# A change to a kernel

A Trainium2 kernel in raw Bass. Each change is traced through the code before it is run; then its result is given, and at the end why.

## The inputs

From the reference program:

~~~python
kernel_name = 'mk_decoder_preln_d2_seqx_r8_8fcdd1'
~~~

The reference program's inputs, by name, type and shape:

~~~text
x: float32 [2, 256, 512]
ctx_4096: float32 [2, 512, 512]
L0_xattn_x1_scale: float32 [1]
L0_xattn_x1_zp: float32 [1]
L0_xattn_x2_scale: float32 [1]
L0_xattn_x2_zp: float32 [1]
L0_ffn_w_gate: float32 [1376, 512]
L0_ffn_w_up: float32 [1376, 512]
L0_ffn_w_down: float32 [512, 1376]
L1_attn_freqs_cos: float32 [1, 64]
L1_attn_freqs_sin: float32 [1, 64]
L1_attn_wq: float32 [4096, 512]
L1_attn_wk: float32 [1024, 512]
L1_attn_wv: float32 [1024, 512]
L1_attn_wo: float32 [512, 4096]
L1_attn_k_cache: float32 [128, 32, 8, 128]
L1_attn_v_cache: float32 [128, 32, 8, 128]
L1_attn_block_idx: int32 [16]
L1_xattn_Wq: float32 [1536, 512]
L1_xattn_Wk: float32 [384, 512]
L1_xattn_Wv: float32 [384, 512]
L1_xattn_Wo: float32 [512, 1536]
L1_ffn_gate_w: float32 [512, 8]
L1_ffn_expert_w: float32 [8, 512, 512]
~~~

## The kernel

This version passes the check below. Parts that the changes do not touch are left out, as marked.

~~~python
from contextlib import ExitStack
import numpy as np
import concourse.bass as bass
from concourse import mybir
F32, BF16, U32, I32 = mybir.dt.float32, mybir.dt.bfloat16, mybir.dt.uint32, mybir.dt.int32
U16 = mybir.dt.uint16
F8, FR = mybir.dt.float8e4, mybir.dt.float32r
ALU, ACT, AX = mybir.AluOpType, mybir.ActivationFunctionType, mybir.AxisListType
P = 128
B, S, D = 2, 256, 512
TOK = B * S
RT = TOK // P
KT = D // P
CTX = 512
TOPK = int(np.log(D))
LAGS = TOPK - 1
HALF = D // 2 + 1
MX = 32
INTER = 1376
IT = -(-INTER // P)
IP = IT * P
ROUND = 1.5 * 2.0 ** 23
EXPONENT = 0x7F800000
EXPONENT16 = 0x7F80
TINY = 2.0 ** -100
# ... lines 26 to 30 left out
KK = KEYS // P
# ... lines 32 to 49 left out
def decoder_kernel(nc, x, ctx, ctx_t, qscale, wgu, wd, dft, idft, nyq, freqs, wq1, wk1, wv1, wo1,
                   kcache, vcache, block_idx, wq2, wk2, wv2, wo2, gate_w, expert_w, out):
    es = ExitStack()
    with es:
# ... lines 54 to 57 left out
        X = sb("X", [P, RT, D])
        h_base = nc.sbuf_base
        H = sb("H", [P, RT, D])
# ... lines 61 to 64 left out
        identf = sb("identf", [P, P])
# ... lines 66 to 69 left out
        stats = sb("stats", [P, RT, 6])
        mean_var = sb("mean_var", [P, RT, 2])
        neg_mean = sb("neg_mean", [P, RT])
        parts2 = sb("parts2", [P, RT, D // 64])
        var_eps = sb("var_eps", [P, RT])
        rstd = sb("rstd", [P, RT])
# ... lines 76 to 79 left out
        dzs = sb("dzs", [P, 2])
        dconst = sb("dconst", [P, 1])
        rowsum = sb("rowsum", [P, RT])
# ... lines 83 to 93 left out
        blkinv = sb("blkinv", [P, IP // MX])
        blkscale = sb("blkscale", [P, IP // MX])
# ... lines 96 to 125 left out
        KNH = parts_at("KNH", base2 + 16384, 2048).rearrange("p (g t) -> p g t", g=KV1)
# ... lines 127 to 134 left out
        G = [at(offset, LAGS * D).rearrange("p (i f) -> p i f", i=LAGS) for offset in (23808, 38144, 0, 11520)]
        DG = [at(34048, 1024), at(21760, 512)]
        KC = at(0, 4096).rearrange("p (b g t) -> p b g t", b=NSEL, g=KV1)
        KN = at(16384, 2048).rearrange("p (g t) -> p g t", g=KV1)
# ... lines 139 to 153 left out
        idle = EV0[:, 0, CTX // P:KK, :].rearrange("p k c -> p (k c)")
# ... lines 155 to 175 left out
        HQ = at(65536, 2048, BF16).rearrange("p (r f) -> p r f", r=RT)
        IQT = at(69632, IP, BF16).rearrange("p (k t) -> p k t", k=IT)
        H8 = at(72448, D, F8)
        HQ_COPY = at(42240, 2048, BF16).rearrange("p (r f) -> p r f", r=RT)
        WGU = at(106688, KT * 2 * IP, BF16).rearrange("p (k c) -> p k c", k=KT)
        WD = at(106688 + KT * 2 * IP * 2, IT * D, BF16).rearrange("p (k o) -> p k o", k=IT)
        WQ = at(86016, 2048).rearrange("p (j k c) -> p j k c", j=GH, k=KT)
        WO = at(94208, 2048).rearrange("p (j o) -> p j o", j=GH)
        QTH = parts_at("QTH", base + 102400, 2048).rearrange("p (j t) -> p j t", j=GH)
# ... lines 185 to 203 left out
        QT = at(133120, 2048).rearrange("p (j t) -> p j t", j=GH)
        KCL = parts_at("KCL", base, 4096).rearrange("p (b g t) -> p b g t", b=NSEL, g=KV1)
        KNL = parts_at("KNL", base + 16384, 2048).rearrange("p (g t) -> p g t", g=KV1)
# ... lines 207 to 209 left out
        QTL = parts_at("QTL", base + 133120, 2048).rearrange("p (j t) -> p j t", j=GH)
        HTL = parts_at("HTL", h_base, 2048).rearrange("p (k t) -> p k t", k=KT)
        OTL = parts_at("OTL", ht_base, 2048).rearrange("p (j t) -> p j t", j=GH)
        PS = es.enter_context(nc.psum_tensor("PS", [P, 8, 512], F32))
        def bank(n):
            return PS[:, n, :]
# ... lines 216 to 224 left out
        names = """x_in qs_in dft_in freqs_in gw_in bidx_in ctxn_in ctxt_in ew_in wx_in0 wx_in1 wx_in2 wx_in3 kc_in vc_in
            wq_rounded cn_scaled cn_clipped
            vn_out0 vn_out1 vr_in v_hi v_ready pt_hi w2_in w2_hi w2_ready
            ek_in spilled kch_ready kcl_ready w_hi w_ready ht_hi ht_lo q_raw q_hi ot_hi exw_hi exw_ready
            wkv_in wo_in exw_in0 exw_in1 h2_out out_done
# ... lines 230 to 236 stand in the diff
            ot_half ot_half_hi ot_half_ev q_moved ot_moved q_psum q_cos q_ready vn_psum vn_ev
            sc_ready nmax_ready exp_done rsum_ready pn_ready pt_psum pt_out1 pt_out0 ot_psum ot_ev
            y_psum y_added
            lg_psum lg_diff lg_exp me_psum me_added""".split()
        s = {n: sem(n) for n in names}
# ... lines 242 to 248 left out
        NCH = IT
        CHUNKS = [2 * D] * NCH + [IP] * (D // P)
        CONTEXT_AT = {0: (0,), 2: (1, 2), 3: (3,), 4: (4,), 5: (5,), 6: (6,), 7: (7,), 13: (8, 9)}
        CONTEXT_LATE = ((10, 11, 12), (13, 14, 15))
        TAPS_AT = {9: 0, 10: 1, 11: 2, 12: 3}
        KPAIRS = KV1 // 2
        def weight_chunk(c):
            return WX[c % 4][:, 0:CHUNKS[c]]
        def chunk_blocks(c):
            return (2, D // MX) if c < NCH else (1, IP // MX)
        def interleaved(ap, c):
            t, _ = chunk_blocks(c)
            return ap.rearrange("p (t e b) -> p t e b", t=t, e=MX)
        def tops(c):
            n, (t, _) = CHUNKS[c], chunk_blocks(c)
            half, quarter = (top_scratch[int(c >= NCH)][:, a:b] for a, b in ((0, n // 2), (n // 2, 3 * n // 4)))
            return [ap.rearrange("p (t e b) -> p t e b", t=t, e=MX >> i + 1) for i, ap in enumerate((half, quarter))]
# ... lines 266 to 268 left out
        def repeated(ap, c):
            t, b = chunk_blocks(c)
            return of_blocks(ap, c).unsqueeze(2).broadcast_to([P, t, MX, b])
# ... lines 272 to 291 left out
        def blocks(ap, n):
            return ap.rearrange("p (b e) -> p b e", e=MX)
        def spread(ap, nb):
            return ap[:, 0:nb].unsqueeze(2).broadcast_to([P, nb, MX])
        block = es.enter_context(nc.Block())
        @block.sync
        def _(sp):
            def load_chunk(c):
                if c >= 4:
                    sp.wait_ge(s["wq_rounded"], c - 3)
                dst = weight_chunk(c)
                if c < NCH:
                    src = wgu[c * 2 * P:(c + 1) * 2 * P, :].rearrange("(t p) f -> p t f", p=P)
                    dst = dst.rearrange("p (t f) -> p t f", t=2)
                else:
                    src = wd[(c - NCH) * P:(c - NCH + 1) * P, :]
                sp.dma_start(dst, src).then_inc(s[f"wx_in{c % 4}"], 16)
            load_chunk(0)
            sp.dma_start(X[:], x.rearrange("(r p) f -> p r f", p=P)).then_inc(s["x_in"], 16)
# ... lines 311 to 322 left out
            sp.wait_ge(s["h_ready"], RT)
# ... lines 324 to 326 left out
            for n in range(1, 4):
                load_chunk(n + 1)
                sp.wait_ge(s["cn_used"], n)
# ... lines 330 to 424 left out
            sp.wait_ge(s["b_psum"], RT)
# ... lines 426 to 438 left out
            sp.wait_ge(s["down_used"], RT)
# ... lines 440 to 459 left out
            for r in range(RT):
                sp.wait_ge(s["me_added"], RT * (NEXP - 1) + r + 1)
                sp.dma_start(out[r * P:(r + 1) * P, :], X[:, r, :]).then_inc(s["out_done"], 16)
            sp.wait_ge(s["out_done"], 16 * RT)
        @block.gpsimd
        def _(pool):
            pool.memset(identf[:], 0.0).then_inc(s["pool_chain"], 1)
# ... lines 467 to 479 left out
            def layer_norm(stage, halves=range(2)):
                if stage < 3:
                    pool.wait_ge(s["ln_var"], stage + 1)
                    pool.tensor_tensor(rstd[:], var_eps[:], minus_half[:], ALU.pow).then_inc(s["ln_rstd"], 1)
                    return
                for half in halves:
                    rows = slice(2 * half, 2 * half + 2)
                    pool.wait_ge(s["ln_var"], norm_steps(stage) + half + 1)
                    pool.tensor_tensor(rstd[:, rows], var_eps[:, rows], minus_half[:, rows], ALU.pow)\
                        .then_inc(s["ln_rstd"], 1)
            layer_norm(0)
            def context_quantised(n):
# ... lines 492 to 495 left out
                pool.tensor_scalar(CQ[:, n // 2, (n % 2) * 2:(n % 2) * 2 + 2, :], CN, qconst[:, 0:1], qconst[:, 1:2],
                                   ALU.mult, ALU.add).then_inc(s["cn_used"], 1)
# ... lines 498 to 502 left out
            pool.wait_ge(s["qs_ready"], 1)
# ... lines 504 to 521 left out
            def attention(first, groups, hd):
                def group(g, gg, first_group=False, last=False):
                    for u in range(UNITS):
                        pool.wait_ge(s["rsum_ready"], UNITS * gg + u + 1)
                        pool.tensor_tensor(PR[:, u % 4, :], PR[:, u % 4, :],
                                           rsum[:, u % 4:u % 4 + 1].broadcast_to([P, KEYS]),
                                           ALU.mult).then_inc(s["pn_ready"], 1)
# ... lines 529 to 561 left out
        def _(act):
            def transposed(i):
                c0 = S if i == 1 else 0
                for k in (0, 2):
                    act.wait_ge(s["ht_psum"], KT * i + k + 1)
                    act.activation(HT[:, k, c0:TOK], bank(k)[:, c0:TOK], ACT.Copy).then_inc(s["ht_act"], 1)
                if i:
                    for k in range(KT):
# ... lines 570 to 572 left out
                        act.activation(fr(HTH[:, k, :]), HT[:, k, :], ACT.Copy).then_inc(s["ht_hi"], 1)
            def squared(stage):
                act.wait_ge(s["ln_mean"], stage + 1)
# ... lines 576 to 578 left out
            def weight_hi(raw, hi, heads=1):
                act.activation(fr(hi), raw, ACT.Copy).then_inc(s["w_hi"], heads)
            def context_step(n):
                act.wait_ge(s["ectx_psum"], n + 1)
                b, m = divmod(n, 8)
                if m < 4:
                    o, i = EK0[:, m, b, 0:CTX], bank(6 + n % 2)[0:HD2, :]
                else:
                    o, i = EV0[:, b, m - 4, :], bank(6 + n % 2)[:, 0:KV2 * HD2]
                act.activation(o, i, ACT.Copy).then_inc(s["ectx_ev"], 1)
            def weight_step(w):
# ... lines 590 to 594 left out
                else:
                    d, part = divmod(w - NCH, 2)
                    k0, k1 = (0, 8) if part == 0 else (8, IT)
                    act.activation(WD[:, k0:k1, d * P:(d + 1) * P],
                                   bankb(4 + w % 2)[:, 0:(k1 - k0) * P].rearrange("p (k c) -> p k c", c=P),
                                   ACT.Copy).then_inc(s["wt_ev"], 1)
            def tap_diagonals(r):
                if r == 0:
                    act.wait_ge(s["tapw_ready"], 1)
                    act.wait_ge(s["ident"], 1)
                    act.wait_ge(s["cn_used"], 4)
# ... lines 606 to 619 left out
            def context_clipped(n):
                act.wait_ge(s["cn_scaled"], n + 1)
                act.activation(CN, CN, ACT.Identity, bias=qconst[:, 2:3]).then_inc(s["act_chain"], 1)
                act.wait_ge(s["act_chain"], 2 * n + 1)
                act.activation(CN, CN, ACT.Relu, bias=qconst[:, 3:4], scale=-1.0).then_inc(s["act_chain"], 1)
                act.wait_ge(s["act_chain"], 2 * n + 2)
                act.activation(CN, CN, ACT.Relu, bias=qconst[:, 4:5], scale=-1.0).then_inc(s["cn_clipped"], 1)
# ... lines 627 to 635 left out
            for c in range(len(CHUNKS)):
# ... lines 637 to 640 left out
                for n in CONTEXT_AT.get(c, ()):
                    context_step(n)
# ... lines 643 to 651 left out
            act.wait_ge(s["dzs_ready"], 1)
            for b in range(B):
                act.wait_ge(s["csum_psum"], b + 1)
                act.activation(CSD[:, b, :], bank(4 + b), ACT.Copy, scale=dzs[:, 0:1]).then_inc(s["csum_used"], 1)
            for n in CONTEXT_LATE[0]:
                context_step(n)
            def quantised_out(r, bk, psum, ready):
                act.wait_ge(s[psum], r + 1)
# ... lines 660 to 671 stand in the diff
                if r >= 2:
                    act.wait_ge(s["sg_free"], r - 1)
                act.activation(SG[r % 2], PS[:, 0:3, :].rearrange("p a n -> p (a n)")[:, 0:IP], ACT.Silu)\
                   .then_inc(s["tanh_ready"], 1)
            def inner_transposed(r, part):
                k0, k1 = ((0, 8), (8, IT))[part]
                act.wait_ge(s["iqt_psum"], 2 * r + part + 1)
                act.activation(IQT[:, k0:k1, :],
                               bankb(6)[:, 0:(k1 - k0) * P].rearrange("p (k c) -> p k c", c=P),
                               ACT.Copy).then_inc(s["iqt_ready"], 1)
# ... lines 682 to 684 left out
            for r in range(1, RT):
                if r == RT - 1:
                    gate_tanh(1)
                quantised_out(r, 6 + r % 2, "hqt_psum", "hqt_ready")
            def new_values_out1(n):
                act.wait_ge(s["vn_psum"], n + 1)
                if n >= 2:
# ... lines 692 to 702 stand in the diff
                if r + 2 < RT:
                    gate_tanh(r + 2)
                elif r == RT - 1:
                    new_values_out1(2)
                inner_transposed(r, 1)
                if r == 0:
                    act.wait_ge(s["spilled"], 32)
                    act.wait_ge(s["kc_in"], 16 * NSEL)
                for b in ((0,), (4,), (8, 12), ())[r]:
# ... lines 712 to 717 stand in the diff
            def rope_cos(n, table):
                act.wait_ge(s["q_psum"], n + 1)
                act.wait_ge(s["q_raw"], n)
                act.activation(QTMP, bank(B_MISC), ACT.Copy, scale=table[:, 0:1]).then_inc(s["q_cos"], 1)
            def attention(first, groups, rotated, hd, new_values_out, prepare):
                tiles = PK if first else GH
                q_out, q_hi, v_out = (Q_OUT2, Q_HI2, V_OUT2) if first else (Q_OUT, Q_HI, V_OUT)
                def queries_out(G, j):
# ... lines 726 to 728 left out
                    else:
# ... lines 730 to 732 left out
                        act.activation(QT[:, j, :], bank(B_MISC), ACT.Copy,
                                       scale=float(hd) ** -0.5).then_inc(s["q_raw"], heads_done(first, j))
                def queries_hi(G, j):
                    act.wait_ge(s["q_raw"], KPAIRS + GH * G + j + 1)
                    act.activation(fr(QTH[:, j, :]), QT[:, j, :], ACT.Copy).then_inc(s["q_hi"], heads_done(first, j))
                def head_out(G, j):
                    act.wait_ge(s["ot_psum"], GH * G + j + 1)
                    act.activation(fr(OTH[0:hd, j, :]), bank(B_OT)[0:hd, :], ACT.Copy).then_inc(s["ot_hi"], 1)
                def exps(U, slot, pair):
                    act.wait_ge(s["nmax_ready"], U + 1)
                    act.activation(PR[:, slot, :], SC[pair][:, 0:KEYS], ACT.Exp, bias=nmax[:, slot:slot + 1],
                                   accum_out=psum_exp[:, slot:slot + 1]).then_inc(s["exp_done"], 1)
                def group(g, tail, last):
                    for u in range(UNITS):
# ... lines 747 to 754 left out
                        for half in range(2):
                            act.wait_ge(s["pt_psum"], 2 * U + half + 1)
                            act.activation(fr(PTH[:, (u // 4) % 2, 3 * half:3 * half + 3, u % 4 * P:(u % 4 + 1) * P]),
                                           bank(B_PT[half])[:, 0:3 * P].rearrange("p (k c) -> p k c", k=3),
                                           ACT.Copy).then_inc(s["pt_hi"], 1)
# ... lines 760 to 771 left out
                        if not first and u == (2 if tail else 4):
                            act.wait_ge(s["vr_in"], 16 * (g + 1))
                            act.activation(fr(VSH), VS1, ACT.Copy).then_inc(s["v_hi"], 1)
                        if first and u == (3 if tail else 4):
                            for i, (a, b) in enumerate(V2_PIECES):
                                act.wait_ge(s["vr_in"], 16 * KV1 + 48 * (g - KV1) + 16 * 3)
                                act.activation(fr(VH2[:, a:b, :]), VR2[i], ACT.Copy).then_inc(s["v_hi"], 1)
# ... lines 779 to 805 left out
            for n in range(KPAIRS + GH):
# ... lines 807 to 809 left out
                act.activation(QTMP, bank(4 + n % 4), ACT.Copy,
                               scale=(rope_k if n < KPAIRS else rope_q)[:, 0:1]).then_inc(s["q_cos"], 1)
            def second_weights_hi():
# ... lines 813 to 816 left out
                act.activation(fr(WK2H), WK2, ACT.Copy).then_inc(s["w2_hi"], 1)
# ... lines 818 to 820 left out
            for h in range(KV2):
                act.activation(fr(EKH[:, h, :, 0:CTX]), EK[:, h, :, 0:CTX], ACT.Copy).then_inc(s["kch_ready"], 1)
            act.activation(fr(WV2H), WV2, ACT.Copy).then_inc(s["w2_hi"], 1)
            transposed(2)
            for n in range(KV2):
                act.wait_ge(s["vn_psum"], 4 + n + 1)
                act.activation(EK[:, n, :, CTX:KEYS], bank(n)[0:HD2, :].rearrange("p (b t) -> p b t", b=B),
                               ACT.Copy).then_inc(s["vn_ev"], 1)
# ... lines 829 to 836 left out
            def first_experts_hi():
                for e in range(2):
                    act.wait_ge(s[f"exw_in{e}"], 16)
                    act.activation(fr(EXWH[:, e]), EXW[:, e], ACT.Copy).then_inc(s["exw_hi"], 1)
# ... lines 841 to 844 left out
            def expert_hi(i, e):
                act.wait_ge(s[f"exw_in{e}"], 16 * (i + 1))
                act.activation(fr(EXWH[:, e]), EXW[:, e], ACT.Copy).then_inc(s["exw_hi"], 1)
# ... lines 848 to 851 left out
        def _(dve):
            chain = [0]
            def step(ins):
                chain[0] += 1
                ins.then_inc(s["dve_chain"], 1)
                dve.wait_ge(s["dve_chain"], chain[0])
            def layer_norm(stage, first=None, second=None):
                if stage < 3:
                    def summed(out):
                        step(dve.tensor_reduce(parts2[:], parts.rearrange("p r (b e) -> p r b e", e=8),
                                               AX.X, ALU.add))
                        step(dve.tensor_reduce(out, parts2[:], AX.X, ALU.add))
                    for r in range(RT):
                        ins = dve.tensor_reduce(parts[:, r, :], X[:, r, :].rearrange("p (b e) -> p b e", e=8),
                                                AX.X, ALU.add)
                    step(ins)
                    summed(mean_var[:, :, 0])
                    dve.tensor_scalar(neg_mean[:], mean_var[:, :, 0], -1.0 / D, None, ALU.mult)\
                       .then_inc(s["ln_mean"], 1)
                    step(dve.tensor_scalar(mean_var[:, :, 0], mean_var[:, :, 0], 1.0 / D, None, ALU.mult))
                    if first:
                        first()
                    for r in range(RT):
                        dve.wait_ge(s["ln_squared"], RT * stage + r + 1)
                        ins = dve.tensor_reduce(parts[:, r, :], H[:, r, :].rearrange("p (b e) -> p b e", e=8),
                                                AX.X, ALU.add)
                    step(ins)
                    summed(var_eps[:])
                    dve.tensor_scalar(var_eps[:], var_eps[:], 1.0 / D, 1e-5, ALU.mult, ALU.add)\
                       .then_inc(s["ln_var"], 1)
# ... lines 882 to 896 stand in the diff
                        ins = dve.bn_aggr(mean_var[:, i, :], stats[:, i, :])
                    step(ins)
                    dve.tensor_scalar(var_eps[:, r - 1:r + 1], mean_var[:, r - 1:r + 1, 1], 1e-5, None, ALU.add)\
                       .then_inc(s["ln_var"], 1)
# ... lines 901 to 910 left out
            def block_scale(src, nb, down):
                step(dve.tensor_reduce(blkamax[:, 0:nb], src, AX.X, ALU.max, apply_absolute_value=True))
                a = blkamax[:, 0:nb].bitcast(U32)
                step(dve.tensor_scalar(a, a, EXPONENT, None, ALU.bitwise_and))
                step(dve.tensor_scalar(blkscale[:, 0:nb], blkamax[:, 0:nb], TINY, down, ALU.max, ALU.mult))
                step(dve.reciprocal(blkinv[:, 0:nb], blkscale[:, 0:nb]))
            def weight_exponents(c):
                dve.wait_ge(s[f"wx_in{c % 4}"], 16 * (c // 4 + 1))
                halves = weight_chunk(c).bitcast(U16).rearrange("p (n h) -> p n h", h=2)
                dve.tensor_scalar(weight_magic(c).bitcast(U16), halves[:, :, 1], EXPONENT16, None, ALU.bitwise_and)\
                   .then_inc(s["wexp_ready"], 1)
            def weight_shifted(c):
                w = weight_chunk(c)
                dve.wait_ge(s["magic_ready"], c + 1)
                dve.scalar_tensor_tensor(w, weight_magic(c), ROUND / 2, w, ALU.mult, ALU.subtract)\
                   .then_inc(s["wx_shifted"], 1)
            def weight_top(c):
# ... lines 928 to 930 left out
                dve.tensor_reduce(of_blocks(block_top[c % 2], c), tops(c)[1].rearrange("p t e b -> p t b e"),
                                  AX.X, ALU.max).then_inc(s["amax_ready"], 1)
            def weight_halves(c, i):
                src = tops(c)[0] if i else interleaved(weight_magic(c), c)
                n = MX >> i + 1
# ... lines 936 to 941 left out
            def weight_rounded(c):
# ... lines 943 to 945 left out
                dve.scalar_tensor_tensor(WQ8[:, c % 2, 0:CHUNKS[c]], weight_magic(c), ROUND / 2, weight_chunk(c),
                                         ALU.mult, ALU.subtract).then_inc(s["wq_rounded"], 1)
            def weight_least(c):
                dve.wait_ge(s["amax_ready"], c + 1)
                dve.tensor_scalar(of_blocks(block_step[c % 2], c), of_blocks(block_top[c % 2], c), 0.25, None, ALU.mult)\
# ... lines 951 to 964 left out
            def weight_step(c, begun=False):
# ... lines 966 to 978 left out
                    weight_top(c + 1)
                weight_capped(c, 1)
                if ahead:
                    weight_least(c + 1)
# ... lines 983 to 996 stand in the diff
                else:
                    q8 = q8.rearrange("p (e b) -> p e b", e=MX)
# ... lines 999 to 1005 stand in the diff
            weight_top(0)
            weight_least(0)
            weight_grid(0)
            dve.wait_ge(s["x_in"], 16)
            layer_norm(0, lambda: weight_shifted(0), lambda: weight_rounded(0))
            dve.wait_ge(s["qs_in"], 16)
            dve.reciprocal(inv_s[:], qs[:].rearrange("p (i c) -> p c i", c=2)[:, 0, :]).then_inc(s["qs_ready"], 1)
            transposed(0)
            def quantised_constants():
                step(dve.tensor_tensor(s12[:], qs[:, 0:1], qs[:, 2:3], ALU.mult))
                step(dve.tensor_scalar(dz[:], qs[:].rearrange("p (i c) -> p c i", c=2)[:, 1, :], -1.0, 128.0,
                                       ALU.mult, ALU.add))
                step(dve.tensor_scalar(dzs[:], dz[:], s12[:, 0:1], None, ALU.mult))
                dve.tensor_scalar(dconst[:], dzs[:, 0:1], dz[:, 1:2], float(D), ALU.mult, ALU.mult)\
                   .then_inc(s["dzs_ready"], 1)
                dve.wait_ge(s["dzs_ready"], 1)
            def rope_constants():
# ... lines 1023 to 1025 left out
                step(dve.tensor_scalar(rope_k[64:128, 1:2], cs[64:128, 1:2], -1.0, None, ALU.mult))
                step(dve.tensor_scalar(rope_q[:], rope_k[:], float(HD1) ** -0.5, None, ALU.mult))
# ... lines 1028 to 1033 left out
            for i in range(2):
                dve.tensor_tensor(SQ[:, i, :], SQ[:, i, :], SQ[:, i + 2, :], ALU.add).then_inc(s["power_ready"], 1)
# ... lines 1036 to 1047 left out
            step(dve.tensor_scalar(rowbase[:], rowbase[:], 2.0 * D, None, ALU.mult))
            dve.tensor_tensor(tapoff[:], top_at[:, :, 0:LAGS],
                              rowbase[:].unsqueeze(2).broadcast_to([P, RT, LAGS]), ALU.add)\
               .then_inc(s["off_ready"], 1)
            step(dve.tensor_reduce(tapm[:], tapv[:], AX.X, ALU.max))
            dve.tensor_tensor(tapv[:], tapv[:], tapm[:].unsqueeze(2).broadcast_to([P, RT, TOPK]), ALU.subtract)\
# ... lines 1054 to 1056 left out
            step(dve.tensor_reduce(tapm[:], tapw[:], AX.X, ALU.add))
            step(dve.reciprocal(tapm[:], tapm[:]))
            dve.tensor_tensor(tapw[:], tapw[:], tapm[:].unsqueeze(2).broadcast_to([P, RT, TOPK]), ALU.mult)\
# ... lines 1060 to 1062 left out
            for r in range(RT):
                dve.wait_ge(s["tap_psum"], r + 1)
                dve.tensor_tensor(X[:, r, :], X[:, r, :], bank(r), ALU.add).then_inc(s["tap_added"], 1)
            dve.wait_ge(s["tap_added"], RT)
            layer_norm(1, quantised_constants, rope_constants)
            dve.wait_ge(s["h_ready"], 2 * RT)
            for r in range(RT):
                h = H[:, r, :]
                step(dve.tensor_scalar(h, h, inv_s[:, 0:1], qs[:, 1:2], ALU.mult, ALU.add))
# ... lines 1072 to 1081 stand in the diff
                dve.scalar_tensor_tensor(X[:, r, :], H[:, r, :], rowsum[:, r:r + 1], X[:, r, :],
# ... lines 1083 to 1097 stand in the diff
                sg = SG[r % 2]
                dve.tensor_tensor(sg, sg, PS[:, 3:6, :].rearrange("p a n -> p (a n)")[:, 0:IP], ALU.mult)\
# ... lines 1100 to 1115 stand in the diff
                dve.scalar_tensor_tensor(dst[0:64, :], bank(bk)[64:128, :], table[64:128, 1:2], QTMP[0:64, :],
                                         ALU.mult, ALU.add)
                dve.scalar_tensor_tensor(dst[64:128, :], bank(bk)[0:64, :], table[0:64, 1:2], QTMP[64:128, :],
                                         ALU.mult, ALU.add).then_inc(s["q_raw"], 1)
            def split_rows(n, lo, raw, hi, heads=1):
# ... lines 1121 to 1124 left out
            def attention(first, groups, rotated, hd, last_queries, prepare):
                tiles = PK if first else GH
                q_out, q_split, v_out = (Q_OUT2, Q_SPLIT2, V_OUT2) if first else (Q_OUT, Q_SPLIT, V_OUT)
                def row_max(U, slot, pair):
                    dve.wait_ge(s["sc_ready"], U + 1)
                    dve.tensor_reduce(nmax[:, slot:slot + 1], SC[pair][:, 0:KEYS], AX.X, ALU.max, negate=True)\
                       .then_inc(s["nmax_ready"], 1)
                def row_sum(U, slot):
                    dve.wait_ge(s["exp_done"], U + 1)
                    dve.reciprocal(rsum[:, slot:slot + 1], psum_exp[:, slot:slot + 1]).then_inc(s["rsum_ready"], 1)
# ... lines 1135 to 1146 left out
                def output_added(G, r, bk):
                    dve.wait_ge(s["y_psum"], RT * G + r + 1)
                    dve.tensor_tensor(X[:, r, :], X[:, r, :], bank(bk), ALU.add).then_inc(s["y_added"], 1)
# ... lines 1150 to 1207 left out
            def first_rows(n):
                if n < KPAIRS:
                    dst, hi, lo = (k[:, 2 * n:2 * n + 2, :].rearrange("p g t -> p (g t)") for k in (KN, KNH, KNL))
                else:
                    dst, hi, lo = (q[:, n - KPAIRS, :] for q in (QT, QTH, QTL))
# ... lines 1213 to 1247 left out
            for r in range(RT):
                ins = dve.max(top8[:, r, :], logit[:, r, :])
            step(ins)
            for r in range(RT):
                ins = dve.max_index(top_at[:, r, :], top8[:, r, :], logit[:, r, :])
# ... lines 1253 to 1259 left out
            for r in range(RT):
                dve.tensor_scalar(wexp[:, r, :], iota8[:], gate_at[:, r, 0:1], gate_p[:, 0, r:r + 1],
                                  ALU.is_equal, ALU.mult)
                ins = dve.tensor_scalar(wexp2[:, r, :], iota8[:], gate_at[:, r, 1:2], gate_p[:, 1, r:r + 1],
# ... lines 1264 to 1266 left out
            def two_experts(i, last):
                for e in range(2):
                    for r in range(RT):
                        dve.wait_ge(s["me_psum"], RT * (2 * i + e) + r + 1)
                        dve.scalar_tensor_tensor(X[:, r, :], bank(4 * e + r), wexp[:, r, bass.ds(2 * i + e, 1)],
                                                 X[:, r, :], ALU.mult, ALU.add).then_inc(s["me_added"], 1)
# ... lines 1273 to 1280 left out
        def _(pe):
            def transposed(i, rows=range(RT)):
                for r in rows:
                    pe.wait_ge(s["h_ready"], RT * (i and i + 2) + r + 1)
# ... lines 1285 to 1293 left out
            def context_step(n):
                b, m = divmod(n, 8)
                pe.wait_ge(s["ctxt_in"], 16 * (b + 1))
                if n >= 2:
                    pe.wait_ge(s["ectx_ev"], n - 1)
                for k in range(KT):
                    if m < 4:
                        mm = pe.matmul(bank(6 + n % 2)[0:HD2, :], EWK[:, k, m * HD2:(m + 1) * HD2], CTXT[:, k, :],
                                       start=k == 0, stop=k == KT - 1)
                    else:
                        mm = pe.matmul(bank(6 + n % 2)[:, 0:KV2 * HD2], CTXT[:, k, (m - 4) * P:(m - 3) * P],
                                       EWV[:, k, :], start=k == 0, stop=k == KT - 1)
                mm.then_inc(s["ectx_psum"], 1)
# ... lines 1307 to 1330 left out
            for n in CONTEXT_AT[0]:
                context_step(n)
            weight_step(1)
            pe.wait_ge(s["power_ready"], 2)
            for r in range(RT):
                o, rows = bank(r)[:, 0:HALF], slice(r * P, (r + 1) * P)
# ... lines 1337 to 1339 left out
            def taps(r):
                pe.wait_ge(s["dg_ready"], TOPK * (r + 1))
                pe.wait_ge(tap_in[r], 16 * LAGS)
                for k in range(TOPK):
                    src = H[:, r, :] if k == LAGS else G[r][:, k, :]
                    mm = pe.matmul(bank(r), tap_diagonal(r, k), src, start=k == 0, stop=k == LAGS)
                mm.then_inc(s["tap_psum"], 1)
            for c in range(2, len(CHUNKS)):
# ... lines 1348 to 1350 left out
                for n in CONTEXT_AT.get(c, ()):
                    context_step(n)
            pe.wait_ge(s["cn_used"], 4)
            pe.wait_ge(s["wt_ev"], steps[0])
            for b in range(B):
                for k in range(KT):
                    mm = pe.matmul(bank(4 + b), onesb[:], CQ[:, b, k, :], start=k == 0, stop=k == KT - 1)
                mm.then_inc(s["csum_psum"], 1)
            def quantised_transposed(r, bk):
                for k in range(KT):
                    mm = pe.transpose(bankb(bk)[:, k * P:(k + 1) * P], HQ[:, r, k * P:(k + 1) * P], identb[:])
                return mm
            for n in CONTEXT_LATE[0]:
# ... lines 1364 to 1372 stand in the diff
                                   start=k == 0, stop=k == KT - 1)
                mm.then_inc(s["b_psum"], 1)
            pe.wait_ge(s["b_used"], RT)
            for n in CONTEXT_LATE[1]:
                context_step(n)
            pe.wait_ge(s["ectx_ev"], 16)
            def ffn_input(r):
                pe.wait_ge(s["hq_ready"], r + 1)
# ... lines 1381 to 1400 left out
            def inner_transposed(r, part):
                if part == 0:
                    pe.wait_ge(s["iq_ready"], r + 1)
                if r or part:
                    pe.wait_ge(s["iqt_ready"], 2 * r + part)
                k0, k1 = ((0, 8), (8, IT))[part]
                for n in range(k0, k1):
# ... lines 1408 to 1418 stand in the diff
            for r in range(1, RT):
                if r == RT - 1:
                    gate(1)
                ffn_input(r)
# ... lines 1423 to 1429 left out
                                   WV1[k // 2][:, k % 2, (n % 2) * 512:(n % 2 + 1) * 512], start=k == 0, stop=k == KT - 1)
                mm.then_inc(s["vn_psum"], 1)
            def new_keys1(n):
                if n < 2:
# ... lines 1434 to 1439 stand in the diff
                                       WK1[:, k, (2 * n + i) * HD1:(2 * n + i + 1) * HD1], HT[:, k, 0:S],
                                       start=k == 0, stop=k == KT - 1)
                mm.then_inc(s["q_psum"], 1)
            for r in range(RT):
# ... lines 1444 to 1475 left out
            def attention(first, groups, hd, keys, new_values):
                def scores(g, U, u, pair):
                    j, r = divmod(u, RT)
                    rows = slice(r * P, (r + 1) * P)
# ... lines 1480 to 1700 left out
def tables():
# ... lines 1702 to 1708 left out
    inv = np.cos(2 * np.pi * np.outer(f, lag) / D) * np.where(f == 0, 1, 2)[:, None] / D
    nyq = (np.cos(np.pi * lag) - 1)[None, :] / D
    fwd = fwd.reshape(KT, P, KT, P).transpose(1, 0, 2, 3)
    inv = inv.reshape(2, P, HALF).transpose(1, 0, 2)
    return fwd.astype(np.float32), inv.astype(np.float32), nyq.astype(np.float32)
def kernel(**inputs):
# ... lines 1715 to 1738 left out
    fwd, inv, nyq = tables()
# ... lines 1740 to 1775 left out
~~~

## The check

Each version is built for the chip and then run in the instruction-level simulator with its race detector on. The run must end, and the outputs must be finite and agree with the reference within bounds. A version can fail by a data race, a semaphore race, a deadlock, NaN or inf, wrong values, a read of memory that it has not written, or a refusal by the build. The simulator fills memory that was never written with NaN and refuses most reads of bytes that still belong to an earlier tile. The race detector takes semaphore waits and drains, with what follows from them, as order. Queue order serves between TensorE's matmuls and transposes, except in the row-tile case below; on another engine it does not order a compute instruction's write after an earlier compute instruction's read, whatever the distance. It also counts as data races, when nothing orders them, two engines on one PSUM bank and 32-partition quadrant, reads included; two matmuls from different row tiles of one tiling mode into one bank and quadrant; and two Pool instructions in which different Q7 cores both read or both write the same 16 partitions, the cores being counted from each operand's start partition. A wait on an engine's compute instruction covers its earlier compute instructions. Most reads of SBUF or PSUM bytes last written under another tensor's name are refused, padding included.

## Change 1, to the kernel above

~~~diff
--- before.py
+++ after.py
@@ -230,7 +230,7 @@
             consts ident rowbase_done iota_done pool_chain act_chain dve_chain
             ln_stats ln_mean ln_squared ln_var ln_rstd h_ready ht_psum ht_act ht_dve
             dft_psum sq_ready power_ready corr_psum tap_diff tap_exp off_ready tapw_ready dg_ready tap_psum tap_added
-            qs_ready dzs_ready row_summed cn_used csum_psum csum_used q1_ready at_psum at_ready b_psum b_used
+            qs_ready dzs_ready row_summed row_const h_act cn_used csum_psum csum_used q1_ready at_psum at_ready b_psum b_used
             wexp_ready wx_shifted tops_ready amax_ready step_ready magic_ready caps_ready wq_capped wq8_ready wt_psum wt_ev ectx_psum ectx_ev
             ht0_psum ht0_ready hq_ready hqt_psum hqt_ready gate_psum up_psum tanh_ready up_used sg_free iq_ready iqt_psum iqt_ready
             down_psum down_used
@@ -660,12 +660,18 @@
                 act.activation(HQT[:, :, r * P:(r + 1) * P], bankb(bk)[:, 0:D].rearrange("p (k c) -> p k c", k=KT),
                                ACT.Copy).then_inc(s[ready], 1)
             for r in range(RT):
-                act.wait_ge(s["q1_ready"], r + 1)
+                quantised_out(r, r, "at_psum", "at_ready")
                 act.activation(HQ_COPY[:, r, :], HQ[:, r, :], ACT.Copy, accum_out=rowsum[:, r:r + 1]).then_inc(s["row_summed"], 1)
-                quantised_out(r, r, "at_psum", "at_ready")
             squared(2)
-            for n in CONTEXT_LATE[1]:
+            for n in CONTEXT_LATE[1][:-1]:
                 context_step(n)
+            act.wait_ge(s["ln_rstd"], 3)
+            for r in (2, 3):
+                act.activation(H[:, r, :], X[:, r, :], ACT.Identity, bias=neg_mean[:, r:r + 1]).then_inc(s["h_act"], 1)
+            for r in (2, 3):
+                act.wait_ge(s["h_act"], r - 1)
+                act.activation(H[:, r, :], H[:, r, :], ACT.Copy, scale=rstd[:, r:r + 1]).then_inc(s["h_act"], 1)
+            context_step(CONTEXT_LATE[1][-1])
             quantised_out(0, 6, "hqt_psum", "hqt_ready")
             def gate_tanh(r):
                 act.wait_ge(s["gate_psum"], r + 1)
@@ -692,11 +698,15 @@
                     act.wait_ge(s[f"vn_out{n % 2}"], 16)
                 act.activation(VNEW[:, n % 2, :], bank(4 + n % 2), ACT.Copy)\
                    .then_inc(s["vn_ev"], 1)
+            def down_out(r):
+                act.wait_ge(s["down_psum"], r + 1)
+                act.activation(X[:, r, :], bank(7), ACT.Copy).then_inc(s["down_used"], 1)
             for r in range(RT):
                 if r == RT - 1:
                     for k in range(KT):
                         act.wait_ge(s["ht0_psum"], k + 1)
                         act.activation(HT[:, k, 0:S], bank(k)[:, 0:S], ACT.Copy).then_inc(s["ht0_ready"], 1)
+                    down_out(RT - 2)
                     new_values_out1(0)
                     new_values_out1(1)
                 inner_transposed(r, 0)
@@ -712,6 +722,8 @@
                     act.activation(fr(KCH[:, b:b + 4]), KC[:, b:b + 4], ACT.Copy).then_inc(s["kch_ready"], 1)
                 act.wait_ge(wq_in[r], 16)
                 weight_hi(WQ[:, r], WQH[:, r])
+                if r != RT - 2:
+                    down_out(r)
             new_values_out1(3)
             act.wait_ge(s["consts"], 2)
             act.activation(gate_e[:], minus_half[:], ACT.Exp).then_inc(s["act_chain"], 1)
@@ -882,15 +894,15 @@
                     if second:
                         second()
                     dve.wait_ge(s["ln_rstd"], stage + 1)
-                normalised(stage, range(RT))
+                normalised(stage, range(2 if stage == 2 else RT))
             def normalised(stage, rows):
                 for r in rows:
                     if stage >= 3 and r % 2 == 0:
                         dve.wait_ge(s["ln_rstd"], norm_steps(stage) + r // 2 + 1)
                     dve.tensor_scalar(H[:, r, :], X[:, r, :], mean_var[:, r, 0:1], rstd[:, r:r + 1],
                                       ALU.subtract, ALU.mult).then_inc(s["h_ready"], 1)
-            def row_stats(stage, r):
-                dve.bn_stats(stats[:, r, :], X[:, r, :]).then_inc(s["ln_stats"], 1)
+            def row_stats(stage, r, src=None):
+                dve.bn_stats(stats[:, r, :], X[:, r, :] if src is None else src).then_inc(s["ln_stats"], 1)
                 if r % 2:
                     dve.wait_ge(s["ln_stats"], RT * (stage - 3) + r + 1)
                     for i in (r - 1, r):
@@ -983,14 +995,16 @@
                     weight_grid(c + 1)
             def act_quant(dst, src, n, q8, natural, transposed_parts=0):
                 nb = n // MX
+                block_scale(blocks(src, n) if natural else src.rearrange("p (e b) -> p b e", e=MX), nb, 16.0)
+                return quantised_row(dst, src, n, q8, natural, blkscale[:, 0:nb], blkinv[:, 0:nb], transposed_parts)
+            def quantised_row(dst, src, n, q8, natural, scale, inv, transposed_parts=0):
+                nb = n // MX
                 if natural:
-                    block_scale(blocks(src, n), nb, 16.0)
-                    step(dve.tensor_tensor(blocks(src, n), blocks(src, n), spread(blkinv, nb), ALU.mult))
+                    step(dve.tensor_tensor(blocks(src, n), blocks(src, n),
+                                           inv.unsqueeze(2).broadcast_to([P, nb, MX]), ALU.mult))
                 else:
-                    block_scale(src.rearrange("p (e b) -> p b e", e=MX), nb, 16.0)
                     src_eb = src.rearrange("p (e b) -> p e b", e=MX)
-                    step(dve.tensor_tensor(src_eb, src_eb, blkinv[:, 0:nb].unsqueeze(1).broadcast_to([P, MX, nb]),
-                                           ALU.mult))
+                    step(dve.tensor_tensor(src_eb, src_eb, inv.unsqueeze(1).broadcast_to([P, MX, nb]), ALU.mult))
                 step(dve.tensor_scalar(q8, src, 7.5 / 64, -7.5 / 64, ALU.min, ALU.max, saturate=False))
                 if natural:
                     q8 = blocks(q8, n).rearrange("p b e -> p e b")
@@ -999,7 +1013,7 @@
                     if transposed_parts:
                         dve.wait_ge(s["iqt_psum"], transposed_parts)
                 return dve.tensor_tensor(dst.rearrange("p (e b) -> p e b", e=MX), q8,
-                                         blkscale[:, 0:nb].unsqueeze(1).broadcast_to([P, MX, nb]), ALU.mult)
+                                         scale.unsqueeze(1).broadcast_to([P, MX, nb]), ALU.mult)
             weight_exponents(0)
             weight_halves(0, 0)
             weight_halves(0, 1)
@@ -1072,10 +1086,12 @@
                 step(dve.tensor_scalar(h, h, 0.0, 255.0, ALU.max, ALU.min))
                 dve.tensor_scalar(HQ[:, r, :], h, ROUND, -(ROUND + 128.0), ALU.add, ALU.add)\
                    .then_inc(s["q1_ready"], 1)
-            dve.wait_ge(s["row_summed"], RT)
             dve.wait_ge(s["csum_used"], B)
-            step(dve.tensor_scalar(rowsum[:], rowsum[:], dzs[:, 1:2], dconst[:, 0:1], ALU.mult, ALU.add))
             for r in range(RT):
+                dve.wait_ge(s["row_summed"], r + 1)
+                dve.tensor_scalar(rowsum[:, r:r + 1], rowsum[:, r:r + 1], dzs[:, 1:2], dconst[:, 0:1],
+                                  ALU.mult, ALU.add).then_inc(s["row_const"], 1)
+                dve.wait_ge(s["row_const"], r + 1)
                 dve.wait_ge(s["b_psum"], r + 1)
                 step(dve.scalar_tensor_tensor(H[:, r, :], bank(4 + r), s12[:, 0:1], CSD[:, r // 2, :],
                                               ALU.mult, ALU.add))
@@ -1083,15 +1099,29 @@
                                          ALU.add, ALU.add).then_inc(s["b_used"], 1)
             dve.wait_ge(s["b_used"], RT)
             layer_norm(2)
-            dve.wait_ge(s["h_ready"], 3 * RT)
-            for r in range(RT):
-                act_quant(HQ[:, r, :], H[:, r, :], D, H8, True).then_inc(s["hq_ready"], 1)
+            dve.wait_ge(s["h_ready"], 2 * RT + 2)
+            act_quant(HQ[:, 0, :], H[:, 0, :], D, H8, True).then_inc(s["hq_ready"], 1)
+            dve.wait_ge(s["hq_ready"], 1)
+            nb = D // MX
+            amax3, scale3, inv3 = (idle[:, 3 * nb * i:3 * nb * (i + 1)] for i in range(3))
+            for r in range(1, RT):
+                if r >= 2:
+                    dve.wait_ge(s["h_act"], r + 1)
+                ins = dve.tensor_reduce(amax3[:, nb * (r - 1):nb * r], blocks(H[:, r, :], D), AX.X, ALU.max,
+                                        apply_absolute_value=True)
+            dve.sem_inc(s["h_ready"], 2)
+            step(ins)
+            step(dve.tensor_scalar(amax3.bitcast(U32), amax3.bitcast(U32), EXPONENT, None, ALU.bitwise_and))
+            step(dve.tensor_scalar(scale3, amax3, TINY, 16.0, ALU.max, ALU.mult))
+            step(dve.reciprocal(inv3, scale3))
+            for r in range(1, RT):
+                of_row = slice(nb * (r - 1), nb * r)
+                quantised_row(HQ[:, r, :], H[:, r, :], D, H8, True, scale3[:, of_row], inv3[:, of_row])\
+                    .then_inc(s["hq_ready"], 1)
                 dve.wait_ge(s["hq_ready"], r + 1)
-            def down_added(r):
+            def down_stats(r):
                 dve.wait_ge(s["down_psum"], r + 1)
-                dve.tensor_tensor(X[:, r, :], X[:, r, :], bank(7), ALU.add).then_inc(s["down_used"], 1)
-                dve.wait_ge(s["down_used"], r + 1)
-                row_stats(3, r)
+                row_stats(3, r, bank(7))
             for r in range(RT):
                 dve.wait_ge(s["tanh_ready"], r + 1)
                 dve.wait_ge(s["up_psum"], r + 1)
@@ -1100,16 +1130,17 @@
                    .then_inc(s["up_used"], 1)
                 dve.wait_ge(s["up_used"], r + 1)
                 if r == RT - 1:
+                    dve.wait_ge(s["down_used"], 2)
                     normalised(3, (0, 1))
                 act_quant(IQ, sg, IP, I8, False, 2 * r).then_inc(s["iq_ready"], 1)
                 dve.sem_inc(s["sg_free"], 1)
                 if r:
-                    down_added(r - 1)
+                    down_stats(r - 1)
             for b in range(0, NSEL, 4):
                 dve.wait_ge(s["kch_ready"], b // 4 + 1)
                 dve.tensor_tensor(fr(KCL[:, b:b + 4]), KC[:, b:b + 4], KCH[:, b:b + 4], ALU.subtract)\
                     .then_inc(s["kcl_ready"], 1)
-            down_added(RT - 1)
+            down_stats(RT - 1)
             dve.wait_ge(s["down_used"], RT)
             def rotate(n, bk, dst, table):
                 dve.wait_ge(s["q_cos"], n + 1)
@@ -1364,9 +1395,13 @@
                 context_step(n)
             pe.wait_ge(s["csum_used"], B)
             pe.wait_ge(s["ectx_ev"], 16 - len(CONTEXT_LATE[1]))
-            for r in range(RT):
+            def cross_rows(r):
                 pe.wait_ge(s["q1_ready"], r + 1)
                 quantised_transposed(r, r).then_inc(s["at_psum"], 1)
+            cross_rows(0)
+            for r in range(RT):
+                if r + 1 < RT:
+                    cross_rows(r + 1)
                 pe.wait_ge(s["at_ready"], r + 1)
                 for k in range(KT):
                     mm = pe.matmul(bank(4 + r), HQT[:, k, r * P:(r + 1) * P], CQ[:, r // 2, k, :],
@@ -1408,11 +1443,13 @@
                     mm = pe.transpose(bankb(6)[:, (n - k0) * P:(n - k0 + 1) * P], IQ[:, n * P:(n + 1) * P], identb[:])
                 mm.then_inc(s["iqt_psum"], 1)
             def down(r):
-                pe.wait_ge(s["iqt_ready"], 2 * r + 2)
                 if r:
                     pe.wait_ge(s["down_used"], r)
+                    pe.wait_ge(s["ln_stats"], r)
+                pe.matmul(bank(7), identf[:], X[:, r, :], start=True, stop=False)
+                pe.wait_ge(s["iqt_ready"], 2 * r + 2)
                 for k in range(IT):
-                    mm = pe.matmul(bank(7), IQT[:, k, :], WD[:, k, :], start=k == 0, stop=k == IT - 1)
+                    mm = pe.matmul(bank(7), IQT[:, k, :], WD[:, k, :], start=False, stop=k == IT - 1)
                 mm.then_inc(s["down_psum"], 1)
             gate(0)
             up(0)
@@ -1434,6 +1471,7 @@
                     pe.wait_ge(s["vn_ev"], n + 3)
                 if n == 3:
                     pe.wait_ge(s["down_used"], RT)
+                    pe.wait_ge(s["ln_stats"], RT)
                 for i in range(2):
                     for k in range(KT):
                         mm = pe.matmul(bank(4 + n)[:, i * S:(i + 1) * S],
~~~

### Trace

1. Hunks in order.
 - Names: semaphores `row_const` and `h_act` added.
 - ACT cross rows: `quantised_out` moves ahead of the `HQ_COPY`/`rowsum` pass and the `q1_ready` wait goes. H rows 2 and 3 of stage 2 are normalised on ACT from `neg_mean` and `rstd`. One context step moves later.
 - ACT: `down_out(r)` copies bank 7 to X row r and increments `down_used`; it is called at the end of trips 0, 1 and 3, and for row 2 inside trip 3.
 - DVE: `normalised` covers rows 0 and 1 at stage 2. `row_stats` takes a source.
 - DVE: `act_quant` is split into scale and `quantised_row`.
 - DVE: `rowsum` constants per row.
 - DVE: rows 1 to 3 scaled together in `idle` (3 × 48 columns), `sem_inc(h_ready, 2)`; `down_added` becomes `down_stats` on bank 7; new wait `down_used` 2.
 - PE: `cross_rows` runs one ahead. `down` adds X through `identf` into bank 7 and waits `ln_stats`. `new_keys1(3)` waits `ln_stats` 4.

2. Cross rows on ACT. Is HQ read before it is written? `quantised_out(r, r, "at_psum", ...)` waits `at_psum` r+1, and PE transposes only after `q1_ready` r+1, so HQ row r is complete. That closes the removed wait for the read. A side effect: `at_ready` r+1 no longer covers the HQ_COPY write of row r, so `b_psum` 4 does not cover the HQ_COPY write of row 3. SP waits `b_psum` RT and then issues work in lines left out. Whether it loads over HQ_COPY at 42240 cannot be told from the printed lines.

3. Row constants. For r=0, DVE waits `row_summed` 1, writes column 0, waits `row_const` 1, then uses it. For r=3 the values are 4 and 4. The column is read only after its own increment, and `dconst` and `dzs` were waited on through `dzs_ready`. PE look-ahead uses banks 0 to 3 for transposes, one each, and banks 4 to 7 for products; row r+1's transpose shares no bank with row r's product. `HQT` is written in separate column ranges.

4. ACT normalisation. `ln_rstd` 3 is the third single increment (stages 0, 1, 2). It follows `ln_var` 3, which follows DVE's reductions of the squares in H, so overwriting H rows 2 and 3 is ordered. First pass: `h_act` 1, 2. Second: waits 1 and 2, increments to 3 and 4. DVE waits 3 for row 2 and 4 for row 3. The value is (X − mean)·rstd, since `neg_mean` carries −1/D. Bias and scale are [128,1] operands, which the Trainium skill's "ScalarE: Activation LUTs" page allows. Values stay right.

5. `h_ready` count. After stage 1 it is 8, rows 0 and 1 make 10, and DVE waits for 10 before the added 2 makes 12. The stage 3 consumer on PE waits 12 + r + 1, matching `RT * (i and i + 2)`. The `sem_inc` comes after `h_act` 4 was waited for, so a waiter for 12 would see finished rows. The count holds.

6. Joint scaling. nb = 16; `amax3`, `scale3` and `inv3` take columns 0–47, 48–95 and 96–143 of `idle`. Each is written before it is read, with `step` between; the last reduce's wait covers the other two. Slices 0:16, 16:32 and 32:48 serve rows 1, 2 and 3. H8 is rewritten only after `hq_ready` r+1. Other users of `idle`, and the range of the spill, are in left-out lines.

7. Residual through PE. X rows are complete by PE's wait for `b_used` 4. `start=True` on the identity product clears bank 7's bits, and the IT products then accumulate with `start=False`; both operands are fp32 in the first, and the product is X. Bank 7 was also the target of the transposes of rows 1 and 3, read by ACT's `quantised_out(3, 7, ...)`. The early product of `down(0)` precedes its `iqt_ready` wait. PE's `inner_transposed(0, 1)` waits `iqt_ready` 1, which ACT gives after that read, so the order holds if `down(0)` is called after it; the call is not printed. For r ≥ 1, `down_used` r and `ln_stats` r together cover both readers before the next start.

8. The two readers of bank 7. ACT: `act.wait_ge(s["down_psum"], r + 1)` then `act.activation(X[:, r, :], bank(7), ACT.Copy)`. DVE: `dve.wait_ge(s["down_psum"], r + 1)` then `dve.bn_stats(stats[:, r, :], bank(7))`. Does anything place one before the other?
 - r=3: before the statistics DVE waits `kch_ready` 1 to 4, all given by ACT in trips 0 to 2, and `down_psum` 4. It waits `down_used` 4 only after `down_stats(RT - 1)`. ACT in trip 3 waits `wq_in` and `down_psum` 4, then copies. Neither engine waits for the other's access.
 - r=0: ACT copies at the end of trip 0 after `down_psum` 1. DVE takes statistics after `act_quant` of row 1, whose waits are `tanh_ready` 2, `up_psum` 2, `iqt_psum` 2 and `down_psum` 1. `tanh_ready` 2 is given by ACT before its loop, and no printed wait names `down_used`.
 - r=2: `down_used` 2 on DVE covers rows 0 and 1 only.
 The Trainium skill's PSUM page says any two different engines on one bank and quadrant collide, a ScalarE read with a VectorE read included. Both reads span all 128 partitions and 512 columns. The earlier version had only DVE read bank 7 for this.

9. Could PE order them for row 3? PE gives `down_psum` 4 once, on the last product, and both readers hang on that increment. PE's later waits `down_used` 4 and `ln_stats` 4 lie after both reads. No path exists.

10. Remaining: the row 1 copy precedes `normalised(3, (0, 1))` by `down_used` 2. `ln_stats` 1 to 4 come from `down_stats`, none of which needs `down(r)` of a later row. No cycle appears in the printed part.

11. Weighing. The unordered pair of reads on bank 7, surest at row 3, holds on every schedule as far as semaphores go. The HQ_COPY write against an SP load and the use of `idle` are only possible. The forecast is a data race, a PSUM bank conflict between `down_out` and `down_stats`.

Verdict before the run: it fails with a data race (chance of passing: 4 in 100).

### Result

The version failed with a data race.

~~~text
PsumBankConflict: PSUM bank conflict (core 0): Activation READ(PS) and the earlier DVE READ(PS) both use PSUM bank 7, partitions 0-31, and nothing orders them: the earlier instruction is DVE instruction #321 and engine Activation is only synchronized with DVE instructions through #313.
Prior Instruction I-3525 : DVE BNStats wait:S[down_psum]>=1 out=[dt.float32@stats_set:[[24, 128], [1, 6]]] in=[dt.float32@PS_set+3584:[[4096, 128], [1, 512]]]  update:S[ln_stats]++1
Current Instruction I-1528 : ACT Activation wait:S[down_psum]>=1 out=[dt.float32@X_set:[[2048, 128], [1, 512]]] in=[dt.float32@PS_set+3584:[[4096, 128], [1, 512]], 0, 1, 0] func=ActivationFunctionType.Copy  update:S[down_used]++1
~~~

## Trying a fix

Step 8 found this: its row 0 case is the message's pair, BNStats I-3525 and Activation I-1528, both waiting only `down_psum` 1 on bank 7. DVE must wait for `down_used`, which ACT's copy already increments; the reverse order would make ACT wait for later DVE work.

~~~diff
--- before.py
+++ after.py
@@ -1121,5 +1121,5 @@
                 dve.wait_ge(s["hq_ready"], r + 1)
             def down_stats(r):
-                dve.wait_ge(s["down_psum"], r + 1)
+                dve.wait_ge(s["down_used"], r + 1)
                 row_stats(3, r, bank(7))
             for r in range(RT):
~~~

`down_used` r+1 follows ACT's read of bank 7 and, through it, PE's last product, so all four statistics come after both. DVE gives `sg_free` and `iq_ready` before each wait, so ACT can reach `down_out`. The new risk is a cycle through left-out SP or PE lines, chiefly before `wq_in` or `vn_psum` in trip 3. A hidden race on HQ_COPY or `idle` remains possible. Passing is more likely than not. Chance of passing: 77 in 100.

The patched version passed the check.

The pass confirms that waiting for `down_used` orders the two readers; the patched version was not run on a chip. The patch cures the fault and keeps statistics from `bank(7)`, with PE's `ln_stats` waits in `down(2)` and `down(3)` still needed. The word "must" in the try is too strong: a wait of ACT's copy for `ln_stats` r+1 would order the same two reads, and no printed line makes a cycle of it, but that version was not run. The later `dve.wait_ge(s["down_used"], 2)` is now redundant, since `down_stats(1)` already waits for it. The risk of a cycle lay in left-out lines; the run ended, so it met none.

## Why change 1 failed

The rule stands in the check and in the Trainium skill's PSUM page: two engines on one bank and quadrant at the same time collide, a ScalarE read with a VectorE read included, and colliding readers mostly get wrong data. Before the change only DVE read bank 7 here, in `down_added`; its statistics came from X in SBUF. A chip would be harmed whenever the reads overlap in time (not run).

The trace in hindsight. The forecast was right. Step 8 decided it, and step 9 closed the path through PE for row 3. Step 11 put row 3 first, while the message reports row 0, a pair that step 8 had also found unordered.

Step 2 (the SP load over `HQ_COPY`), step 6 (other users of `idle`) and step 7 (where `down(0)` is called) rested on left-out lines. The patched version keeps those lines unchanged, so under this check none of the three is a fault.

To carry over. When a PSUM result gains a second reader on another engine, look for an order between the two readers, by a wait of one on the other or by a chain of waits through a third engine; a shared wait on the producer, and the next writer waiting for both, leave the reads unordered. The same holds for any accesses of two engines to one bank and quadrant, writes included, whatever columns they touch.
